# A change to a kernel

A Trainium2 kernel in raw Bass. Each change is traced through the code before it is run; then its result is given, and at the end why.

## The inputs

From the reference program:

~~~python
kernel_name = 'mk_xattn_ffn_d1_seqx_r4_aff8f9'
~~~

The reference program's inputs, by name, type and shape:

~~~text
x: float32 [4, 512, 512]
ctx_1024: float32 [4, 512, 256]
fside_BxSx2_0: float32 [4, 512, 2]
L0_xattn_Wq: float32 [512, 512]
L0_xattn_Wkv: float32 [256, 1024]
L0_xattn_Wout: float32 [512, 512]
L0_xattn_bout: float32 [512]
L0_ffn_w_fc: float32 [2048, 512]
L0_ffn_w_proj: float32 [512, 2048]
~~~

## The kernel

This version passes the check below. Parts that the changes do not touch are left out, as marked.

~~~python
import math
from contextlib import ExitStack
import concourse.bass as bass
from concourse import mybir
F32 = mybir.dt.float32
F32R = mybir.dt.float32r
BF16 = mybir.dt.bfloat16
F16 = mybir.dt.float16
ACT = mybir.ActivationFunctionType
ALU = mybir.AluOpType
AX = mybir.AxisListType
P = 128
BATCH, SEQ, DIM, CTX = 4, 512, 512, 256
HEADS, HEAD = 32, 16
FFN = 4 * DIM
TILES = BATCH * SEQ // P
CHUNKS = SEQ // P
KX, KC = DIM // P, CTX // P
GH = 4
HG = HEADS // GH
GROUPS = BATCH * HG
# ... lines 22 to 28 stand in the diff
Q_B = 128.0
ROUNDER = 1.5 * 2.0 ** 23
TWO_PI_HIGH = 6.28125
TWO_PI_LOW = 2 * math.pi - TWO_PI_HIGH
PI_BELOW = 3.1415925
# ... lines 34 to 40 stand in the diff
HALF = FFN // 2
X1_SLOTS, H_SLOTS, U_SLOTS = 5, 4, 3
SUMS = 2 * GH * SEQ // P
def need(eng, semaphore, value):
    if value > 0:
        eng.wait_ge(semaphore, value)
class Region:
    def __init__(self, tensor):
        self.tensor, self.used = tensor, 0
    def take(self, words, dt=F32):
        flat = self.tensor[:, self.used:self.used + words]
        self.used += words
        return flat if dt == F32 else flat.bitcast(dt)
class Memory:
    def __init__(self, nc, stack):
        def sb(name, shape, dt):
            return stack.enter_context(nc.sbuf_tensor(name, shape, dt))
        self.ident = sb("ident", [P, P], F32)
        self.ternary_words = sb("ternary_words", [P, GROUPS * DIM // 2], F32)
        self.stack_words = sb("stack_words", [P, 2 * STACK_SLOTS * GH * SEQ // 2], F32)
        self.probs_words = sb("probs_words", [P, CHUNKS * GH * SEQ], F32)
        self.attn_words = sb("attn_words", [P, BATCH * KX * SEQ], F32)
        self.wT = self.ternary_words[:].bitcast(F16).rearrange("p (n d) -> p n d", d=DIM)
        half = STACK_SLOTS * GH * SEQ // 2
# ... lines 65 to 70 stand in the diff
        f32r = lambda where, name, n, width: [where.enter_context(nc.sbuf_tensor(f"{name}_{part}", [P, n, width], F32R))[:]
                                              for part in ("high", "low")]
        with ExitStack() as under_values:
            self.wout_parts = f32r(under_values, "wout", KX, DIM)
            mixT_even = f32r(under_values, "mixT_even", KX, P)
        self.v_words = sb("v_words", [P, GROUPS * CHUNKS * GW], F32)
        self.v_all = self.v_words[:].rearrange("p (g c e) -> p g c e", c=CHUNKS, e=GW)
        with ExitStack() as early:
            self.wq_sb, self.wk_sb, self.wv_sb = (
                f32r(early, name, n, DIM) for name, n in (("wq", KX), ("wk", KC), ("wv", KC)))
            self.xT, self.ctxT = f32r(early, "xT", 2, DIM), f32r(early, "ctxT", 2, CTX)
        with ExitStack() as under_raw:
            under_raw.enter_context(nc.sbuf_tensor("ahead_of_raw", [P, 6 * DIM], F32))
            self.mixT = [mixT_even, f32r(under_raw, "mixT_odd", KX, P)]
        self.late_words = sb("late_words", [P, 22 * DIM], F32)
        self.banks = stack.enter_context(nc.psum_tensor("banks", [P, 8, SEQ], F32))
        self.q_parts = nc.dram_tensor("q_parts", [GROUPS, PARTS, GW, SEQ], BF16).ap()
        self.k_parts = nc.dram_tensor("k_parts", [GROUPS, PARTS, GW, SEQ], BF16).ap()
        self.o_rows = nc.dram_tensor("o_rows", [GROUPS, P, SEQ], F32).ap()
        self.inverse_rows = nc.dram_tensor("inverse_rows", [PAIRS, 2 * GH, SEQ], F32).ap()
        self.sb = sb
class Project:
    def __init__(self, nc, mem, sem):
        self.nc, self.mem = nc, mem
        low, high = Region(mem.probs_words), Region(mem.attn_words)
        blocks = lambda words, n: words.rearrange("p (k d) -> p k d", k=n)
        self.wq_raw = blocks(low.take(KX * DIM), KX)
# ... lines 98 to 106 left out
        self.parts = tables.take(2 * 2 * PARTS * KX * P, BF16).rearrange(
            "p (i s t k r) -> p i s t k r", i=2, s=2, t=PARTS, k=KX)
# ... lines 109 to 113 left out
        sb = mem.sb
        self.abs_sums = sb("abs_sums", [P, 2, TILES], F32)
        self.abs_sum = sb("abs_sum", [P, 2], F32)
        self.gamma_eps = sb("gamma_eps", [P, 2], F32)
# ... lines 118 to 123 stand in the diff
        self.rstd = sb("rstd", [P, 2, 3], F32)
        banks = mem.banks
        self.xT_bank, self.ctxT_bank, self.v_bank = banks[:, 0], banks[:, 1, 0:CTX], banks[:, 2]
        self.in_bank = [banks[:, 3], banks[:, 4]]
# ... lines 128 to 131 left out
        self.piece_of_w_loaded = [sem(f"piece_of_w_loaded_{k}") for k in range(KX)]
        self.pos_turned = sem("pos_turned")
        self.row_ones_set = sem("row_ones_set")
# ... lines 135 to 137 left out
        self.parts_stored = [sem(f"parts_stored_{i}") for i in range(2)]
        self.w_high_ready = sem("w_high_ready")
        self.piece_ready = [sem(f"piece_ready_by_{engine}") for engine in ("act", "pool")]
# ... lines 141 to 173 left out
    def wq_high(self, k):
        return self.piece_ready[k % 2], k // 2 + 1 + k % 2
    def wq_low(self, k):
        return (self.w_low_ready, KC + 2 + k) if k < KX - 1 else (self.piece_ready[1], 4)
    def part_now(self, n, s, part):
        half = n % 2
        return self.parts[:, n % 4 // 2, s, part, :, half * P:(half + 1) * P]
# ... lines 181 to 188 left out
    def load_first(self, sp, x, ctx, pos, wq, wkv):
# ... lines 190 to 194 left out
        sp.dma_start(self.wv_raw, wkv_rows[:, :, DIM:2 * DIM]).then_inc(self.w_loaded["wv"], DMA)
        for k in range(KX):
            sp.dma_start(self.wq_raw[:, k], wq[k * P:(k + 1) * P]).then_inc(self.piece_of_w_loaded[k], DMA)
        self.load_x(sp, x, 1)
# ... lines 199 to 206 stand in the diff
        sp.dma_start(self.ffn_piece[:, i, 0], w_fc.rearrange("(o p) d -> o p d", p=P)[n]
                     ).then_inc(self.piece_loaded[i], DMA)
        sp.dma_start(self.ffn_piece[:, i, 1], w_proj.rearrange("(o p) d -> o p d", p=P)[n // 4, :, i * DIM:(i + 1) * DIM]
                     ).then_inc(self.piece_loaded[i], DMA)
    def store_parts(self, sp, n):
        pair = n % 4 // 2
        views = [where.rearrange("(b k g) t e c -> b g t e k c", b=BATCH, k=KX)
                 for where in (self.mem.k_parts, self.mem.q_parts)]
        done = [self.first_done, self.second_done, self.third_done]
        for s, part in ((0, 0), (0, 1), (1, 0), (0, 2), (1, 1), (1, 2)):
            sp.wait_ge(done[part][s], n + 1)
            for g in range(2):
                sp.dma_start(views[s][n // 4, g, part, :, :, pair * 2 * P:(pair + 1) * 2 * P],
                             self.parts[g * GW:(g + 1) * GW, pair, s, part]).then_inc(self.parts_stored[pair], DMA)
    def turn_positions(self, pe):
        pe.wait_ge(self.w_loaded["pos"], DMA)
        for a in range(AXES):
            mm = self.nc.tensor.transpose(self.pos_bank[:, a], self.pos_rows[:, :, a], self.mem.ident[0:TILES, 0:TILES])
        mm.then_inc(self.pos_turned, 1)
    def turn_ctx(self, pe, n):
        pe.wait_ge(self.ctx_loaded[n % INPUT_SLOTS], (n // INPUT_SLOTS + 1) * DMA)
        need(pe, self.ctx_low_ready, n)
        for k in range(KC):
            mm = self.nc.tensor.transpose(self.ctxT_bank[:, k * P:(k + 1) * P],
                                          self.ctx_sb[:, n % INPUT_SLOTS, k * P:(k + 1) * P], self.mem.ident[:])
        mm.then_inc(self.ctx_turned, 1)
    def turn_x(self, pe, n):
        pe.wait_ge(self.xn_ready, n + 1)
        need(pe, self.x_low_ready, n)
        for k in range(KX):
            mm = self.nc.tensor.transpose(self.xT_bank[:, k * P:(k + 1) * P], self.xn[:, n % 2, k * P:(k + 1) * P],
                                          self.mem.ident[:])
        mm.then_inc(self.x_turned, 1)
    def product(self, pe, out, lhs, slot, rhs, low_ready, done, high=None, low=None, between=None):
        count = rhs[0].shape[1]
        for a, b in ((0, 0), (0, 1), (1, 0)):
# ... lines 243 to 246 left out
            for k in range(count):
# ... lines 248 to 251 left out
                mm = self.nc.tensor.matmul(out, lhs[a][:, slot, k * P:(k + 1) * P], rhs[b][:, k, :],
                                           start=(a + b + k == 0), stop=(a == 1 and k == count - 1))
        mm.then_inc(done, 1)
    def project_k(self, pe, n):
        high = [(self.w_high_ready, 1), (self.piece_ready[1], 1)] if n == 0 else None
# ... lines 257 to 261 left out
    def project_v(self, pe, n):
        high, low = [[(ready, count)] * KC if n == 0 else None
                     for ready, count in ((self.w_high_ready, 2), (self.w_low_ready, KC + 1))]
# ... lines 265 to 267 left out
    def project_q(self, pe, n, between=None):
        high = [self.wq_high(k) for k in range(KX)] if n == 0 else None
        low = [self.wq_low(k) for k in range(KX)] if n == 0 else None
# ... lines 271 to 274 left out
    def turn_rotated(self, pe, n, s):
        pe.wait_ge(self.summed[s], n + 1)
        need(pe, self.rest_done[s], n)
        for k in range(KX):
            mm = self.nc.tensor.transpose(self.turned_bank[s][:, k * P:(k + 1) * P],
                                          self.rotated[s][:, k * P:(k + 1) * P], self.mem.ident[:])
        mm.then_inc(self.turned[s], 1)
# ... lines 282 to 286 left out
    def sum_ffn(self, dve):
        dve.wait_ge(self.piece_summed, 2 * TILES)
        dve.tensor_reduce(self.abs_sum[:], self.abs_sums[:], AX.X, ALU.add).then_inc(self.abs_summed, 1)
# ... lines 290 to 336 left out
    def rope_products(self, dve, n, s):
        by_tile = lambda t: t.rearrange("p (t a) -> p t a", t=TILES)[:, n]
        table = lambda t, w: by_tile(t).unsqueeze(1).unsqueeze(3).to_broadcast([P, HG, w, GH])
        view = lambda t: t.rearrange("p (g d h) -> p g d h", g=HG, h=GH)
        pairs = lambda t, r: t.rearrange("p (g a r h) -> p g a r h", g=HG, r=2, h=GH)[:, :, :, r]
        dve.wait_ge(self.projected[s], n + 1)
        need(dve, self.summed[s], n)
        dve.tensor_tensor(view(self.straight[s]), view(self.in_bank[s]), table(self.cosine, HEAD), ALU.mult)
# ... lines 345 to 347 left out
    def take_first(self, dve, n, s):
# ... lines 349 to 352 left out
        dve.tensor_tensor(self.rest[s].rearrange("p (k c) -> p k c", k=KX),
                          self.turned_bank[s].rearrange("p (k c) -> p k c", k=KX),
# ... lines 355 to 370 left out
    def save_ctx(self, act, n):
# ... lines 372 to 374 left out
        act.copy(self.ctxT[0][:, r], self.ctxT_bank).then_inc(self.ctxT_saved, 1)
    def save_x(self, act, n):
# ... lines 377 to 379 left out
        act.copy(self.xT[0][:, r], self.xT_bank).then_inc(self.xT_saved, 1)
    def weight_high(self, act, loaded, high, raw, ready):
        act.wait_ge(loaded, DMA)
        act.copy(high, raw).then_inc(ready, 1)
    def take_sines(self, act):
        act.wait_ge(self.angles_ready, 1)
        act.activation(self.sine, self.angle[:].rearrange("p t a f -> p (t a f)"), ACT.Sin).then_inc(self.sines_ready, 1)
        act.activation(self.cosine.rearrange("p (t r) -> p t r", r=2),
                       self.shifted.unsqueeze(2).to_broadcast([P, TILES * ANGLES, 2]), ACT.Sin
# ... lines 389 to 395 left out
    def save_v(self, act, n):
        act.wait_ge(self.v_projected, n + 1)
        out = self.mem.v_all.rearrange("p (b g) c e -> p b c g e", b=BATCH)[:, n // CHUNKS, n % CHUNKS]
        act.copy(out, self.v_bank.rearrange("p (g e) -> p g e", g=HG)).then_inc(self.v_saved, 1)
    def first_part(self, act, n, s):
        need(act, self.parts_stored[n % 4 // 2], n // 4 * PAIR_STORES)
        act.wait_ge(self.turned[s], n + 1)
        act.copy(self.part_now(n, s, 0), self.turned_bank[s].rearrange("p (k c) -> p k c", k=KX)
                 ).then_inc(self.first_done[s], 1)
    def second_part(self, act, n, s):
        act.wait_ge(self.rest_done[s], n + 1)
        act.copy(self.part_now(n, s, 1), self.rest[s].rearrange("p (k c) -> p k c", k=KX)
# ... lines 408 to 414 left out
        mem = self.mem
# ... lines 416 to 423 left out
    def weight_low_too(self, pool, ready, low, raw, high):
        pool.wait_ge(*ready)
        pool.tensor_tensor(low, raw, high.bitcast(F32), ALU.subtract).then_inc(self.piece_ready[1], 1)
# ... lines 427 to 442 left out
    def last_part(self, pool, n, s):
        pool.wait_ge(self.second_done[s], n + 1)
        pool.tensor_tensor(self.part_now(n, s, 2), self.rest[s].rearrange("p (k c) -> p k c", k=KX),
                           self.part_now(n, s, 1), ALU.subtract).then_inc(self.third_done[s], 1)
class Attend:
    EARLY = 2
    SINGLES = EARLY * GH * CHUNKS
# ... lines 450 to 455 stand in the diff
        self.probs = mem.probs_words[:].rearrange("p (c h q) -> p c h q", c=CHUNKS, h=GH)
        self.attnT = mem.attn_words[:].rearrange("p (i q) -> p i q", q=SEQ)
        late = Region(mem.late_words)
        slots = lambda words, n: words.rearrange("p (s q) -> p s q", s=n)
        self.o_ring = slots(late.take(O_SLOTS * SEQ), O_SLOTS)
        self.numer = slots(late.take(2 * SEQ), 2)
        self.inverse = slots(late.take(2 * SEQ), 2)
        self.raw = slots(late.take(2 * DIM), 2)
        self.v_ones = late.take(2 * CHUNKS * GH * 2 * HEAD).rearrange("p (s c h e) -> p s c h e", s=2, c=CHUNKS, h=GH)
# ... lines 465 to 470 stand in the diff
        self.neg_max = sb("neg_max", [P, 2, GH * CHUNKS], F32)
        self.max_parts = sb("max_parts", [P, 2, P], BF16)
        self.max_rows = sb("max_rows", [P, 2, P], BF16)
        self.score_slot = [banks[:, 0:2], banks[:, 2:4]]
        self.early_bank = banks[:, 7]
        self.pv_bank = banks[:, 7]
        self.st_bank = [banks[:, 4 + i] for i in range(self.ST_BANKS)]
        self.stacks_loaded = [sem(f"stacks_loaded_{i}") for i in range(STACK_SLOTS)]
        self.max_loaded = [sem(f"max_loaded_{i}") for i in range(STACK_SLOTS)]
# ... lines 480 to 484 left out
        self.o_stored = [sem(f"o_stored_{i}") for i in range(O_SLOTS)]
        self.sums_loaded = [sem(f"sums_loaded_{i}") for i in range(2)]
        self.rows_set = sem("rows_set")
        self.scores_ready = sem("scores_ready")
        self.scores_read = sem("scores_read")
        self.early_ready = sem("early_ready")
# ... lines 491 to 494 left out
        self.st_ready = sem("st_ready")
        self.exp_done = sem("exp_done")
        self.pv_done = sem("pv_done")
        self.o_saved = sem("o_saved")
# ... lines 499 to 504 left out
    def early_of(self, s):
        at = s - self.FIRST_STEP
        if not 0 <= at < len(self.PER_STEP):
# ... lines 508 to 526 stand in the diff
        if g >= 2:
            sp.wait_ge(self.max_loaded[(g - 2) % STACK_SLOTS], ((g - 2) // STACK_SLOTS + 1) * DMA)
# ... lines 529 to 535 stand in the diff
        need(sp, self.ternary_ready, n - 1)
        if n % 2 == 0:
            sp.dma_start(self.raw[:, 0], w_fc.rearrange("(i h p) d -> h i p d", h=2, p=P)[half, n // 4]
                         ).then_inc(self.raw_loaded[0], DMA)
        else:
            sp.dma_start(self.raw[:, 1].rearrange("p (r c) -> p r c", r=2),
                         w_proj.rearrange("(h r p) (i c) -> h i p r c", h=2, p=P, c=2 * P)[half, n // 4]
                         ).then_inc(self.raw_loaded[1], DMA)
    def turn_weight(self, sp, n):
        sp.wait_ge(self.ternary_ready, n + 1)
        sp.dma_start_transpose(self.mem.wT[:, n].rearrange("p (k r) -> p k r", k=KX), self.ternary[:, n % 2]
                               ).then_inc(self.wT_turned[n % 2], DMA)
    def store_sums(self, sp, g):
        sp.wait_ge(self.o_saved, g + 1)
        sp.dma_start(self.mem.o_rows[g], self.o_ring[:, g % O_SLOTS]).then_inc(self.o_stored[g % O_SLOTS], DMA)
    def load_sums(self, sp, pair):
        r = pair % 2
        for g in (2 * pair, 2 * pair + 1):
            sp.wait_ge(self.o_stored[g % O_SLOTS], (g // O_SLOTS + 1) * DMA)
        need(sp, self.inverse_stored[r], pair // 2 * DMA)
        heads = self.mem.o_rows[2 * pair:2 * pair + 2].rearrange("g (j t d) q -> t d (g j) q", t=2, d=HEAD)
        sp.dma_start(self.sums[:, r], heads[1, 0].rearrange("h (x y) -> h x y", y=SUMS)
                     ).then_inc(self.sums_loaded[r], DMA)
    def store_inverse(self, sp, pair):
        sp.wait_ge(self.inverted, pair + 1)
        sp.dma_start(self.mem.inverse_rows[pair].rearrange("h (x y) -> (h x) y", y=SUMS), self.sums[:, pair % 2]
                     ).then_inc(self.inverse_stored[pair % 2], DMA)
    def load_quotients(self, sp, pair):
        r = pair % 2
        sp.wait_ge(self.inverse_stored[r], (pair // 2 + 1) * DMA)
        need(sp, self.divided, pair - 1)
        rows = self.mem.o_rows[2 * pair:2 * pair + 2].rearrange("g (j t d) q -> t (g j) d q", t=2, d=HEAD)
        sp.dma_start(self.numer[:, r], rows[0]).then_inc(self.inverse_loaded[r], DMA)
        sp.dma_start(self.inverse[:, r], self.mem.inverse_rows[pair].unsqueeze(1).to_broadcast([2 * GH, HEAD, SEQ])
                     ).then_inc(self.inverse_loaded[r], DMA)
    def pack_sums(self, sp, s):
        if 0 <= s - 4 < GROUPS:
            self.store_sums(sp, s - 4)
        if s % 2 == 0 and 0 <= s - 6 < GROUPS:
            self.load_sums(sp, (s - 6) // 2)
        if s % 2 == 0 and 0 <= s - 8 < GROUPS:
# ... lines 577 to 586 stand in the diff
        if g == self.EARLY and j == 1:
# ... lines 588 to 618 stand in the diff
        if c == 0:
            pe.wait_ge(self.v_staged, g + 1)
            if g < 2:
                pe.wait_ge(self.pads_ready, g + 2)
# ... lines 623 to 625 left out
            need(pe, self.o_saved, g)
        for j in range(GH):
            mm = self.nc.tensor.matmul(self.pv_bank[32 * j:32 * j + 32], self.v_ones[:, g % 2, c, j, :],
                                       self.probs[:, c, j, :], start=(c == 0), stop=(c == CHUNKS - 1))
        mm.then_inc(self.pv_done, 1)
    def keep_running(self, pe, bank, count):
        for i in range(count):
            self.nc.tensor.matmul(bank, self.mem.k_stack[0:STACK, 0, 0, 0:P], self.mem.q_stack[0:STACK, 0, 0, :],
                                  start=True, stop=True)
    def begin(self, pe):
        self.scores(pe, self.EARLY, 0)
        self.scores(pe, self.EARLY, 1)
        pe.wait_ge(self.prj.multiplied[1], TILES)
        self.keep_running(pe, self.st_bank[0], 4)
        self.scores_turned(pe, 0, 0)
        self.scores_turned(pe, 0, 1)
# ... lines 642 to 652 stand in the diff
                self.scores_turned(pe, turned, 4 * c + 2)
            if c == 0 and before >= 0:
                self.weigh_v(pe, before, CHUNKS - 1)
            if c > 0 and 0 <= turned < GROUPS:
# ... lines 657 to 664 stand in the diff
        g, at = i // (GH * CHUNKS), i % (GH * CHUNKS)
        dve.wait_ge(self.early_ready, i + 1)
        dve.tensor_reduce(self.maxima[:, g, at:at + 1], self.early_bank, AX.X, ALU.max).then_inc(self.early_read, 1)
    def row_maxima(self, dve, g, j):
# ... lines 669 to 684 stand in the diff
        if head == 0:
            need(act, self.pv_done, (g - 1) * CHUNKS + c + 1)
        act.activation(self.probs[:, c, head, :], self.st_bank[(g * 16 + k) % self.ST_BANKS], ACT.Exp,
                       scale=1 / math.sqrt(HEAD)).then_inc(self.exp_done, 1)
    def split_maxima(self, pool, g):
        r, half = g % 2, GH * CHUNKS
        if g < self.EARLY:
            pool.wait_ge(self.early_read, (g + 1) * GH * CHUNKS)
        else:
            pool.wait_ge(self.scores_read, (g + 1 - self.EARLY) * 2 * GH)
        pool.tensor_scalar(self.neg_max[:, r], self.maxima[:, r], -1.0, None, ALU.mult).then_inc(self.neg_ready, 1)
        need(pool, self.max_turned[r], g // 2 * DMA)
        pool.wait_ge(self.neg_ready, g + 1)
        pool.tensor_scalar(self.max_parts[:, r, 0:half], self.neg_max[:, r], 1.0, None, ALU.mult
                           ).then_inc(self.high_ready, 1)
        pool.wait_ge(self.high_ready, g + 1)
        pool.tensor_tensor(self.max_parts[:, r, half:2 * half], self.neg_max[:, r], self.max_parts[:, r, 0:half],
# ... lines 702 to 715 left out
    def set_pads(self, pool, slot):
        pool.memset(self.v_ones[:, slot, :, :, HEAD:2 * HEAD], 1.0).then_inc(self.pads_ready, 1)
    def stage_v(self, pool, g):
        need(pool, self.pv_done, (g - 1) * CHUNKS)
        pool.tensor_copy(self.v_ones[:, g % 2, :, :, 0:HEAD],
                         self.mem.v_all[:, g].rearrange("p c (h d) -> p c h d", h=GH)).then_inc(self.v_staged, 1)
    def divide(self, pool, pair):
        pool.wait_ge(self.inverse_loaded[pair % 2], (pair // 2 + 1) * 2 * DMA)
        pool.tensor_tensor(self.attnT[:, pair], self.numer[:, pair % 2], self.inverse[:, pair % 2], ALU.mult
                           ).then_inc(self.divided, 1)
class Rows:
    LOW_BY_WOUT = 2 + 2 * KX
    def __init__(self, nc, mem, att, sem):
        self.nc, self.mem, self.att, self.prj = nc, mem, att, att.prj
        sb, late, banks = mem.sb, att.late, mem.banks
        blocks = lambda words, n: words.rearrange("p (k d) -> p k d", k=n)
        self.x1 = [late.take(DIM) for i in range(X1_SLOTS - 1)]
        self.u_parts = late.take(2 * DIM, F16).rearrange("p (s t c) -> p s t c", s=2, t=2)
        self.uT = late.take(U_SLOTS * DIM, F16).rearrange("p (s i r) -> p s i r", s=U_SLOTS, r=P)
        self.wout_parts, self.mixT = mem.wout_parts, mem.mixT
        self.wout_raw = blocks(mem.v_words[:, 2 * KX * DIM:3 * KX * DIM], KX)
        values = Region(mem.v_words)
        values.take(2 * KX * DIM + 2 * DIM)
# ... lines 739 to 743 left out
        self.x1.append(late.take(DIM))
        self.half_max = late.take(2)
        self.h = mem.probs_words[:].rearrange("p (s c) -> p s c", s=H_SLOTS)
        stacks = Region(mem.stack_words)
        self.h_parts = stacks.take(2 * FFN, F16).rearrange("p (s t c) -> p s t c", s=2, t=2)
        self.hT = stacks.take(2 * FFN, F16).rearrange("p (s t k r) -> p s t k r", s=2, t=2, r=P)
        self.fcT = mem.wT.rearrange("p (o q w) (k c) -> p w k o q c", q=4, w=2, k=KX)[:, 0]
# ... lines 751 to 767 left out
        self.h_turned = [[sem(f"h_turned_{slot}_{part}") for part in range(2)] for slot in range(2)]
        self.last_turned = [[sem(f"last_turned_{part}_{half}") for half in range(2)] for part in range(2)]
# ... lines 770 to 802 left out
    def load_bias(self, sp, bout):
        sp.wait_ge(self.prj.w_low_ready, self.LOW_BY_WOUT)
        sp.dma_start(self.bout_sb, bout.rearrange("(a d) -> a d", a=1).to_broadcast([P, DIM])
                     ).then_inc(self.bout_loaded, DMA)
    def load_weight(self, sp, wout, k):
        sp.wait_ge(self.att.v_staged, 3 * HG)
        sp.dma_start(self.wout_raw[:, k], wout[k * P:(k + 1) * P]).then_inc(self.prj.piece_of_w_loaded[k], DMA)
    def load_x(self, sp, x, n):
        if n < 2:
            sp.wait_ge(self.att.v_staged, 3 * HG + HG // 2)
# ... lines 813 to 820 left out
    def turn_h(self, sp, n, part):
        r = n % 2
        if part == 0:
# ... lines 824 to 827 left out
        sp.dma_start_transpose(self.hT[:, r, part], self.h_parts[:, r, part]).then_inc(self.h_turned[r][part], DMA)
    def turn_last(self, sp, part, half):
        n, k = TILES - 1, FFN // P // 2
        r, done = n % 2, self.h_first if part == 0 else self.parts_ready
        sp.wait_ge(done, n + 1 + half)
        if part + half == 0:
            need(sp, self.proj_ready, n - 1)
        sp.dma_start_transpose(self.hT[:, r, part, half * k:(half + 1) * k], self.h_parts[:, r, part, half * HALF:(half + 1) * HALF]
                               ).then_inc(self.last_turned[part][half], DMA)
# ... lines 837 to 840 left out
    def mix_third(self, pe, i):
        n, (a, b) = i // 3, ((0, 0), (0, 1), (1, 0))[i % 3]
        if i % 3 == 0:
            pe.wait_ge(self.mixT_high, n + 1)
            if n == 0:
                pe.wait_ge(self.prj.w_low_ready, self.LOW_BY_WOUT)
                pe.wait_ge(self.att.scores_read, (GROUPS - self.att.EARLY) * 2 * GH)
# ... lines 848 to 850 left out
        for k in range(KX):
            mm = self.nc.tensor.matmul(self.y_bank[n % 2], self.mixT[n % 2][a][:, k], self.wout_parts[b][:, k, :],
                                       start=(a + b + k == 0), stop=(a == 1 and k == KX - 1))
        if a == 1:
            mm.then_inc(self.mix_ready, 1)
# ... lines 856 to 858 left out
    def expand(self, pe, n, o):
# ... lines 860 to 866 left out
        for k in range(KX):
            for part in range(2):
                mm = self.nc.tensor.matmul(self.fc_bank[o], self.uT[:, n % U_SLOTS, part * KX + k],
                                           self.fcT[:, k, o], start=(k + part == 0), stop=(k == KX - 1 and part == 1))
        mm.then_inc(self.fc_ready, 1)
    def contract(self, pe, n):
        r = n % 2
        if n == 1:
            pe.wait_ge(self.att.o_saved, GROUPS)
        need(pe, self.y_ready, n - 1)
        for part in range(2):
            if n < TILES - 1:
                pe.wait_ge(self.h_turned[r][part], (n // 2 + 1) * DMA)
            for k in range(FFN // P):
                if n == TILES - 1 and k % (HALF // P) == 0:
                    pe.wait_ge(self.last_turned[part][k // (HALF // P)], DMA)
                mm = self.nc.tensor.matmul(self.proj_bank[r], self.hT[:, r, part, k], self.projT[:, k // 2, k % 2],
                                           start=(k + part == 0), stop=(part == 1 and k == FFN // P - 1))
        mm.then_inc(self.proj_ready, 1)
# ... lines 886 to 898 left out
    def quantise_u(self, dve, n):
# ... lines 900 to 903 left out
        dve.tensor_reduce(now(0), self.centred[:, r], AX.X, ALU.max, apply_absolute_value=True).then_inc(self.u_step, 1)
# ... lines 905 to 941 left out
    def clip_h(self, dve, n):
# ... lines 943 to 946 left out
        dve.tensor_reduce(scale(0), now, AX.X, ALU.max, apply_absolute_value=True).then_inc(self.h_step, 1)
# ... lines 948 to 968 left out
    def halves(self, n):
        return [self.h[:, n % H_SLOTS, half * HALF:(half + 1) * HALF] for half in range(2)]
    def clip_last(self, dve):
# ... lines 972 to 975 left out
        for half in range(2):
            dve.wait_ge(self.h_centred, n + 1 + half)
            dve.tensor_reduce(self.half_max[:, half:half + 1], halves[half], AX.X, ALU.max, apply_absolute_value=True
# ... lines 979 to 987 left out
        for half in range(2):
            dve.tensor_scalar(halves[half], halves[half], scale(2), Q_B, ALU.mult, ALU.min).then_inc(self.last_clipped, 1)
            dve.wait_ge(self.last_clipped, 1 + half)
            dve.tensor_scalar(self.h_parts[:, r, 0, half * HALF:(half + 1) * HALF], halves[half], -Q_B, None, ALU.max
                              ).then_inc(self.h_first, 1)
    def split_last(self, dve):
# ... lines 994 to 997 left out
        for half in range(2):
            part = self.h_parts[:, r, :, half * HALF:(half + 1) * HALF]
            dve.wait_ge(self.h_first, n + 1 + half)
            dve.scalar_tensor_tensor(part[:, 1], halves[half], -Q_B, part[:, 0], ALU.max, ALU.subtract
# ... lines 1002 to 1015 left out
    def weight_high(self, act, k):
        act.wait_ge(self.prj.piece_of_w_loaded[k], 2 * DMA)
        act.copy(self.wout_parts[0][:, k], self.wout_raw[:, k]).then_inc(self.prj.w_high_ready, 1)
    def turned_rows(self, n):
        return self.att.attnT[:, n // CHUNKS * KX:(n // CHUNKS + 1) * KX, n % CHUNKS * P:(n % CHUNKS + 1) * P]
    def mix_high(self, act, n):
# ... lines 1022 to 1025 left out
        act.wait_ge(self.att.divided, (n // CHUNKS + 1) * KX)
        need(act, self.mix_ready, n - 1)
        act.copy(self.mixT[n % 2][0], self.turned_rows(n)).then_inc(self.mixT_high, 1)
# ... lines 1029 to 1082 left out
def xattn_ffn(nc, x, ctx, pos, wq, wkv, wout, bout, w_fc, w_proj, out):
    with ExitStack() as stack:
        def sem(name):
            return stack.enter_context(nc.semaphore(name))
        mem = Memory(nc, stack)
        prj = Project(nc, mem, sem)
        att = Attend(nc, mem, prj, sem)
        prj.att = att
# ... lines 1091 to 1096 stand in the diff
            prj.load_first(sp, x, ctx, pos, wq, wkv)
            prj.set_rows(sp, att.rows_set)
            prj.load_ctx(sp, ctx, 2)
            prj.load_x(sp, x, 2)
            for s in range(TILES + 6):
# ... lines 1102 to 1104 left out
                if within(s - 2, TILES):
                    prj.load_piece(sp, w_fc, w_proj, s - 2)
                if s == TILES + 4:
                    sp.wait_ge(prj.projected[1], TILES)
                    att.load_weight(sp, w_fc, w_proj, 0)
                    att.load_weight(sp, w_fc, w_proj, 1)
# ... lines 1111 to 1118 stand in the diff
            att.load_max(sp, 1)
            for s in range(GROUPS + 3):
# ... lines 1121 to 1137 stand in the diff
                    att.turn_weight(sp, s - 2)
                if s == GROUPS - 1:
                    rows.load_bias(sp, bout)
                if GROUPS - 6 <= s < GROUPS - 2:
                    rows.load_weight(sp, wout, s - GROUPS + 6)
# ... lines 1143 to 1148 left out
            for s in range(TILES + 3):
# ... lines 1150 to 1157 left out
                if s == TILES:
                    for part, half in ((0, 0), (0, 1), (1, 0), (1, 1)):
                        rows.turn_last(sp, part, half)
# ... lines 1161 to 1167 left out
        def _(pe):
# ... lines 1169 to 1202 left out
            att.keep_running(pe, att.early_bank, 6)
# ... lines 1204 to 1206 left out
            rows.mix_third(pe, 2 * CHUNKS)
# ... lines 1208 to 1216 left out
        def _(dve):
            plain = lambda t: t.rearrange("p k (g d h) -> p (k g) d h", h=GH, d=HEAD)
            order = lambda t: t.rearrange("p k (g h d) -> p (k g) d h", h=GH, d=HEAD)
# ... lines 1220 to 1222 left out
            for k in range(KC):
                prj.weight_low(dve, ((prj.w_high_ready, 1), (prj.piece_ready[1], 1))[k], plain(one(prj.wk_sb[1], k)),
# ... lines 1225 to 1232 left out
            for k in range(KX - 1):
                prj.weight_low(dve, prj.wq_high(k), plain(one(prj.wq_sb[1], k)),
                               order(one(prj.wq_raw, k)), plain(one(prj.wq_sb[0], k)))
# ... lines 1236 to 1261 left out
            prj.sum_ffn(dve)
            att.row_maxima(dve, 2, 0)
            prj.take_first(dve, TILES - 1, 1)
            for s in range(2, GROUPS):
# ... lines 1266 to 1287 stand in the diff
                if within(s - 3, TILES) and s != TILES:
                    rows.finish(dve, s - 3)
                if 3 <= s + 2 < TILES:
                    rows.add_residual(dve, s + 2)
# ... lines 1292 to 1308 left out
        def _(act):
            plain = lambda t: t.rearrange("p k (g d h) -> p (k g) d h", h=GH, d=HEAD)
            order = lambda t: t.rearrange("p k (g h d) -> p (k g) d h", h=GH, d=HEAD)
# ... lines 1312 to 1319 left out
            prj.weight_high(act, prj.piece_of_w_loaded[0], plain(one(prj.wq_sb[0], 0)), order(one(prj.wq_raw, 0)),
                            prj.piece_ready[0])
# ... lines 1322 to 1324 left out
            prj.weight_high(act, prj.piece_of_w_loaded[2], plain(one(prj.wq_sb[0], 2)), order(one(prj.wq_raw, 2)),
                            prj.piece_ready[0])
# ... lines 1327 to 1347 left out
                    prj.second_part(act, s - 4, 1)
                if s == TILES + 2:
                    act.preload_act_table(ACT.Exp)
            for s in range(2, GROUPS + 3):
# ... lines 1352 to 1357 stand in the diff
                        rows.weight_high(act, 2 * (s - GROUPS + 4) + 1)
                    if k == 12 and s == GROUPS - 2:
                        rows.mix_high(act, 0)
                    if k == 10 and s == GROUPS:
# ... lines 1362 to 1383 left out
        def _(pool):
# ... lines 1385 to 1388 left out
            pool.memset(prj.row_ones.bitcast(mybir.dt.uint32), 0x3F803F80).then_inc(prj.row_ones_set, 1)
            pool.memset(mem.half_power[:], -0.5).then_inc(prj.power_set, 1)
            pool.memset(prj.ones[:], 1.0).then_inc(prj.ones_ready, 1)
            pool.memset(att.max_parts[:, :, 2 * GH * CHUNKS:P], 0.0).then_inc(att.pads_ready, 1)
# ... lines 1393 to 1395 left out
            plain = lambda t, k: t[:, k:k + 1].rearrange("p k (g d h) -> p (k g) d h", h=GH, d=HEAD)
            order = lambda t, k: t[:, k:k + 1].rearrange("p k (g h d) -> p (k g) d h", h=GH, d=HEAD)
            prj.weight_high_too(pool, prj.w_loaded["wk"], plain(prj.wk_sb[0], 1), order(prj.wk_raw, 1), prj.piece_ready[1])
            prj.spread(pool, 0)
            for k in (1, 3):
                prj.weight_high_too(pool, prj.piece_of_w_loaded[k], plain(prj.wq_sb[0], k), order(prj.wq_raw, k),
                                    prj.piece_ready[1])
            prj.spread(pool, 1)
            prj.weight_low_too(pool, (prj.piece_ready[1], 3), plain(prj.wq_sb[1], KX - 1), order(prj.wq_raw, KX - 1),
# ... lines 1405 to 1410 stand in the diff
                    prj.sum_products(pool, s - 4, 1)
                    prj.last_part(pool, s - 4, 0)
                if s < TILES:
# ... lines 1414 to 1478 left out
_OUTS = [((BATCH, SEQ, DIM), "float32")]
# ... lines 1480 to 1497 left out
~~~

## The check

Each version is built for the chip and then run in the instruction-level simulator with its race detector on. The run must end, and the outputs must be finite and agree with the reference within bounds. A version can fail by a data race, a semaphore race, a deadlock, NaN or inf, wrong values, a read of memory that it has not written, or a refusal by the build. The simulator fills memory that was never written with NaN and refuses most reads of bytes that still belong to an earlier tile.

## Change 1, to the kernel above

~~~diff
--- before.py
+++ after.py
@@ -22,7 +22,10 @@
 PAIRS = GROUPS // 2
 GW = GH * HEAD
 PARTS = 3
-STACK = 6 * HEAD
+MAIN = 3 * HEAD
+HALF_ROWS = 64
+MAX_ROW = HALF_ROWS + MAIN
+STACK = MAX_ROW + 2
 AXES, FREQS = 2, 4
 ANGLES = AXES * FREQS
 LN_EPS, FFN_EPS = 1e-5, 1e-6
@@ -34,7 +37,8 @@
 DMA = 16
 PAIR_STORES = DMA * 2 * 2 * PARTS
 STACK_SLOTS = 4
-STACK_LOADS = DMA * 7
+STACK_PAIRS = 3
+STACK_LOADS = DMA * (7 + 8)
 INPUT_SLOTS = 4
 QUARTERS = FFN // DIM
 O_SLOTS = 2
@@ -65,6 +69,7 @@
         stacks = [self.stack_words[:, i * half:(i + 1) * half].bitcast(BF16).rearrange("p (s h c) -> p s h c", h=GH, c=SEQ)
                   for i in range(2)]
         self.q_stack, self.k_stack = stacks
+        self.both_stacks = self.stack_words[:].bitcast(BF16).rearrange("p (n h c) -> p n h c", h=GH, c=SEQ)
         self.gammas = sb("gammas", [P, 2], F32)
         self.limits = sb("limits", [P, 2, 2], F32)
         self.half_power = sb("half_power", [P, 1], F32)
@@ -118,6 +123,7 @@
         self.ones = sb("ones", [P, P], F32)
         self.pos_rows = self.rotated[1][0:TILES, 0:P * AXES].rearrange("t (p a) -> t p a", a=AXES)
         self.row_ones = self.rotated[0][0:2, 0:SEQ // 2]
+        self.row_zeros = self.wq_raw[0:HEAD, KX - 1]
         self.angle = sb("angle", [P, TILES, AXES, FREQS], F32)
         self.stats = sb("project_stats", [P, 2, 6], F32)
         self.moments = sb("project_moments", [P, 2, 2], F32)
@@ -199,8 +205,13 @@
         self.load_ctx(sp, ctx, 1)
     def set_rows(self, sp, rows_set):
         sp.wait_ge(self.row_ones_set, 1)
-        sp.dma_start(self.mem.k_stack[STACK:STACK + 2].bitcast(F32).rearrange("p s h (r c) -> p (s h r) c", c=SEQ // 2),
+        sp.dma_start(self.mem.k_stack[MAX_ROW:MAX_ROW + 2].bitcast(F32).rearrange("p s h (r c) -> p (s h r) c", c=SEQ // 2),
                      self.row_ones.unsqueeze(1).to_broadcast([2, STACK_SLOTS * GH, SEQ // 2])).then_inc(rows_set, DMA)
+    def clear_rows(self, sp, rows_set):
+        sp.wait_ge(self.row_ones_set, 2)
+        for first, heads in ((STACK - 2 - HEAD, slice(0, 2)), (0, slice(2, 4))):
+            sp.dma_start(self.mem.both_stacks[first:first + HEAD, :, heads].rearrange("p n h c -> p n (h c)").bitcast(F32),
+                         self.row_zeros.unsqueeze(1).to_broadcast([HEAD, 2 * STACK_SLOTS, SEQ])).then_inc(rows_set, DMA)
     def load_piece(self, sp, w_fc, w_proj, n):
         i = n % INPUT_SLOTS
         need(sp, self.piece_summed, (n - INPUT_SLOTS + 1) * 2)
@@ -450,6 +461,9 @@
     FIRST_STEP = 9
     PER_STEP = (2, 3, 3, 3, 3, 4, 4, 4, 3, 3)
     ST_BANKS = 3
+    LEAD = 2
+    Q_RUNS = (((0, 0, 1), (1, 0, 3), (4, 1, 1), (5, 0, 1)), ((0, 0, 3), (3, 0, 1), (4, 0, 2)))
+    K_RUNS = (((0, 0, 2), (2, 0, 1), (3, 0, 3)), ((0, 2, 1), (1, 1, 1), (2, 0, 1), (3, 0, 2), (5, 0, 1)))
     def __init__(self, nc, mem, prj, sem):
         self.nc, self.mem, self.prj = nc, mem, prj
         sb, banks = mem.sb, mem.banks
@@ -465,6 +479,8 @@
         self.below = late.take(DIM // 2, F16)
         self.ternary = slots(late.take(DIM, F16), 2)
         assert late.used == 8 * DIM + 2 * DIM + DIM // 2 + DIM
+        self.late_stacks = late.tensor[:, late.used:late.used + 2 * 2 * GH * SEQ // 2].bitcast(BF16).rearrange(
+            "p (t s h c) -> p t s h c", t=2, s=2, h=GH)
         self.late = late
         self.sums = sb("sums", [P, 2, SUMS], F32)
         self.maxima = sb("maxima", [P, 2, GH * CHUNKS], F32)
@@ -508,19 +524,35 @@
             return []
         first = sum(self.PER_STEP[:at])
         return list(range(first, first + self.PER_STEP[at]))
-    def load_stacks(self, sp, g):
-        mem, slot = self.mem, g % STACK_SLOTS
-        for pair in range(2):
-            sp.wait_ge(self.prj.parts_stored[pair], PAIR_STORES * (g // HG + 1))
-        need(sp, self.st_ready, (g - STACK_SLOTS + 1) * 16)
-        for stack_sb, where, runs in (
-            (mem.q_stack, mem.q_parts, ((0, 0, 3), (3, 0, 2), (5, 0, 1))),
-            (mem.k_stack, mem.k_parts, ((0, 1, 1), (1, 0, 1), (2, 0, 1), (3, 0, 3))),
-        ):
-            src = where[g].rearrange("t (d h) c -> (t d) (h c)", h=GH)
+    def stack_pair(self, t, pair):
+        r = pair % STACK_PAIRS
+        if r == STACK_PAIRS - 1:
+            return self.late_stacks[:, t]
+        return (self.mem.q_stack, self.mem.k_stack)[t][:, 2 * r:2 * r + 2]
+    def stack(self, t, g):
+        return self.stack_pair(t, g // 2)[:, g % 2]
+    def begin_late_stacks(self, sp):
+        late = self.late_stacks.rearrange("p t s h c -> p (t s) h c")
+        for first, heads in ((MAX_ROW - HEAD, slice(0, 2)), (0, slice(2, 4))):
+            rows = slice(first, first + HEAD)
+            sp.dma_start(late[rows, :, heads].rearrange("p n h c -> p n (h c)"),
+                         self.mem.k_stack[rows, :, heads].rearrange("p n h c -> p n (h c)")).then_inc(self.rows_set, DMA)
+        rows = slice(MAX_ROW, MAX_ROW + 2)
+        sp.dma_start(self.late_stacks[rows, 1].rearrange("p s h c -> p (s h) c"),
+                     self.mem.k_stack[rows, 0:2].rearrange("p s h c -> p (s h) c")).then_inc(self.rows_set, DMA)
+    def load_stacks(self, sp, pair, half):
+        mem, g = self.mem, 2 * pair
+        for i in range(2):
+            sp.wait_ge(self.prj.parts_stored[i], PAIR_STORES * (g // HG + 1))
+        need(sp, self.st_ready, (g - 2 * STACK_PAIRS + 2) * 16)
+        for t, where, runs in ((0, mem.q_parts, self.Q_RUNS[half]), (1, mem.k_parts, self.K_RUNS[half])):
+            src = where[g:g + 2].rearrange("g t (d h) c -> (t d) g (h c)", h=GH)
             for to, part, count in runs:
-                sp.dma_start(stack_sb[to * HEAD:(to + count) * HEAD, slot].rearrange("p h c -> p (h c)"),
-                             src[part * HEAD:(part + count) * HEAD]).then_inc(self.stacks_loaded[slot], DMA)
+                row = (to + half) * HEAD
+                sp.dma_start(self.stack_pair(t, pair)[row:row + count * HEAD, :, 2 * half:2 * half + 2].rearrange(
+                                 "p s h c -> p s (h c)"),
+                             src[part * HEAD:(part + count) * HEAD, :, half * 2 * SEQ:(half + 1) * 2 * SEQ]
+                             ).then_inc(self.stacks_loaded[pair % STACK_PAIRS], DMA)
     def turn_max(self, sp, g):
         sp.wait_ge(self.split_ready, g + 1)
         sp.wait_ge(self.pads_ready, 1)
@@ -529,7 +561,7 @@
         sp.dma_start_transpose(self.max_rows[:, g % 2], self.max_parts[:, g % 2]).then_inc(self.max_turned[g % 2], DMA)
     def load_max(self, sp, g):
         sp.wait_ge(self.max_turned[g % 2], (g // 2 + 1) * DMA)
-        sp.dma_start(self.mem.q_stack[STACK:STACK + 2, g % STACK_SLOTS].rearrange("p h (c q) -> p (h c) q", c=CHUNKS),
+        sp.dma_start(self.stack(0, g)[MAX_ROW:MAX_ROW + 2].rearrange("p h (c q) -> p (h c) q", c=CHUNKS),
                      self.max_rows[0:2 * GH * CHUNKS, g % 2]).then_inc(self.max_loaded[g % STACK_SLOTS], DMA)
     def load_weight(self, sp, w_fc, w_proj, n):
         half = n % 4 // 2
@@ -577,10 +609,16 @@
             self.store_inverse(sp, (s - 8) // 2)
         if s % 2 == 1 and 0 <= s - 9 < GROUPS:
             self.load_quotients(sp, (s - 9) // 2)
+    def wait_stacks(self, pe, g):
+        pe.wait_ge(self.stacks_loaded[g // 2 % STACK_PAIRS], (g // 2 // STACK_PAIRS + 1) * STACK_LOADS)
+    def main_product(self, out, g, head, c):
+        first = head // 2 * HALF_ROWS
+        rows = slice(first, first + MAIN)
+        return self.nc.tensor.matmul(out, self.stack(0, g)[rows, head, c * P:(c + 1) * P], self.stack(1, g)[rows, head, :],
+                                     start=True, stop=True)
     def scores(self, pe, g, j):
-        head, slot = j // 2, g % STACK_SLOTS
         if j == 0:
-            pe.wait_ge(self.stacks_loaded[slot], (g // STACK_SLOTS + 1) * STACK_LOADS)
+            self.wait_stacks(pe, g)
         if g == self.EARLY and j == 0:
             pe.wait_ge(self.prj.x_low_ready, TILES)
             pe.wait_ge(self.prj.ctx_low_ready, TILES)
@@ -588,31 +626,32 @@
             pe.wait_ge(self.prj.v_saved, TILES)
             pe.wait_ge(self.prj.multiplied[0], TILES)
         need(pe, self.scores_read, (g - self.EARLY) * 2 * GH + j - 1)
-        for i in range(2):
-            c = j % 2 * 2 + i
-            mm = self.nc.tensor.matmul(self.score_slot[j % 2][:, i],
-                                       self.mem.q_stack[0:STACK, slot, head, c * P:(c + 1) * P],
-                                       self.mem.k_stack[0:STACK, slot, head, :], start=True, stop=True)
+        for half in range(2):
+            mm = self.main_product(self.score_slot[j % 2][:, half], g, j // CHUNKS + 2 * half, j % CHUNKS)
         mm.then_inc(self.scores_ready, 1)
+    def scores_ahead(self, pe, i):
+        if i // (2 * GH) < GROUPS:
+            self.scores(pe, i // (2 * GH), i % (2 * GH))
     def early_scores(self, pe, i):
         g, head, c = i // (GH * CHUNKS), i // CHUNKS % GH, i % CHUNKS
-        if i % (GH * CHUNKS) == 0:
-            pe.wait_ge(self.stacks_loaded[g], STACK_LOADS)
+        if i == 0:
+            self.wait_stacks(pe, g)
         need(pe, self.early_read, i)
-        self.nc.tensor.matmul(self.early_bank, self.mem.q_stack[0:STACK, g, head, c * P:(c + 1) * P],
-                              self.mem.k_stack[0:STACK, g, head, :], start=True, stop=True).then_inc(self.early_ready, 1)
+        self.main_product(self.early_bank, g, head, c).then_inc(self.early_ready, 1)
     def scores_turned(self, pe, g, k):
         c, head, slot = k // GH, k % GH, g % STACK_SLOTS
         if k == 0:
             if g == 0:
-                pe.wait_ge(self.rows_set, DMA)
+                pe.wait_ge(self.rows_set, 3 * DMA)
+            if g == 2 * (STACK_PAIRS - 1):
+                pe.wait_ge(self.rows_set, 6 * DMA)
             pe.wait_ge(self.max_loaded[slot], (g // STACK_SLOTS + 1) * DMA)
         if g == 0 and k < 3:
             pe.wait_ge(*((self.prj.multiplied[1], TILES), (self.prj.rest_done[0], TILES), (self.prj.rest_done[1], TILES))[k])
         need(pe, self.exp_done, g * 16 + k + 1 - self.ST_BANKS)
         self.nc.tensor.matmul(self.st_bank[(g * 16 + k) % self.ST_BANKS],
-                              self.mem.k_stack[0:STACK + 2, slot, head, c * P:(c + 1) * P],
-                              self.mem.q_stack[0:STACK + 2, slot, head, :], start=True, stop=True
+                              self.stack(1, g)[0:STACK, head, c * P:(c + 1) * P],
+                              self.stack(0, g)[0:STACK, head, :], start=True, stop=True
                               ).then_inc(self.st_ready, 1)
     def weigh_v(self, pe, g, c):
         pe.wait_ge(self.exp_done, g * 16 + GH * (c + 1))
@@ -642,11 +681,11 @@
     def tensor_step(self, pe, s, rows_meanwhile=None):
         turned, before = s - 2, s - 3
         for c in range(CHUNKS):
-            begun = s == self.EARLY and c == 0
+            begun, ahead = s == self.EARLY and c == 0, s * 2 * GH + 2 * c + self.LEAD
             if 0 <= turned < GROUPS and not begun:
                 self.scores_turned(pe, turned, 4 * c)
-            if s < GROUPS and not begun:
-                self.scores(pe, s, 2 * c)
+            if not begun:
+                self.scores_ahead(pe, ahead)
             if 0 <= turned < GROUPS and not begun:
                 self.scores_turned(pe, turned, 4 * c + 1)
             if 0 <= turned < GROUPS:
@@ -657,8 +696,9 @@
                 self.weigh_v(pe, turned, c - 1)
             if 0 <= turned < GROUPS:
                 self.scores_turned(pe, turned, 4 * c + 3)
-            if s < GROUPS and not begun:
-                self.scores(pe, s, 2 * c + 1)
+            if begun:
+                self.scores_ahead(pe, ahead)
+            self.scores_ahead(pe, ahead + 1)
             if rows_meanwhile and 0 <= turned < GROUPS:
                 rows_meanwhile(pe, (s - GROUPS) * CHUNKS + c)
     def early_maxima(self, dve, i):
@@ -669,16 +709,16 @@
         dve.wait_ge(self.scores_ready, (g - self.EARLY) * 2 * GH + j + 1)
         if j == 0:
             need(dve, self.split_ready, g - 1)
-        dve.tensor_reduce(self.maxima[:, g % 2, 2 * j:2 * j + 2], self.score_slot[j % 2], AX.X, ALU.max
+        dve.tensor_reduce(self.maxima[:, g % 2].rearrange("p (x i) -> p x i", x=2)[:, :, j], self.score_slot[j % 2], AX.X, ALU.max
                           ).then_inc(self.scores_read, 1)
     def invert_sums(self, dve, pair):
         r = pair % 2
         dve.wait_ge(self.sums_loaded[r], (pair // 2 + 1) * DMA)
         dve.reciprocal(self.sums[:, r], self.sums[:, r]).then_inc(self.inverted, 1)
-    def save_sums(self, dve, g):
-        need(dve, self.o_stored[g % O_SLOTS], g // O_SLOTS * DMA)
-        dve.wait_ge(self.pv_done, (g + 1) * CHUNKS)
-        dve.tensor_copy(self.o_ring[:, g % O_SLOTS], self.pv_bank).then_inc(self.o_saved, 1)
+    def save_sums(self, act, g):
+        need(act, self.o_stored[g % O_SLOTS], g // O_SLOTS * DMA)
+        act.wait_ge(self.pv_done, (g + 1) * CHUNKS)
+        act.copy(self.o_ring[:, g % O_SLOTS], self.pv_bank).then_inc(self.o_saved, 1)
     def exponentials(self, act, g, k):
         c, head = k // GH, k % GH
         act.wait_ge(self.st_ready, g * 16 + k + 1)
@@ -1091,6 +1131,7 @@
         rows = Rows(nc, mem, att, sem)
         filled, pads_set = sem("filled"), sem("pads_set")
         within = lambda n, count: 0 <= n < count
+        EARLY_LOADS = {8: (0, (0, 1)), 12: (1, (0,)), 14: (1, (1,))}
         block = stack.enter_context(nc.Block())
         @block.sync
         def _(sp):
@@ -1111,8 +1152,11 @@
                     att.turn_max(sp, 1)
                 if within(s - 5, TILES) and (s - 5) % 2 == 1:
                     prj.store_parts(sp, s - 5)
-                if s in (8, 10, 13, 15):
-                    att.load_stacks(sp, (8, 10, 13, 15).index(s))
+                if s == 4:
+                    prj.clear_rows(sp, att.rows_set)
+                if s in EARLY_LOADS:
+                    for half in EARLY_LOADS[s][1]:
+                        att.load_stacks(sp, EARLY_LOADS[s][0], half)
                 if s == TILES + 3:
                     att.turn_max(sp, 0)
                     att.load_max(sp, 0)
@@ -1121,17 +1165,20 @@
                 if s == 2:
                     for pair in range(2):
                         sp.wait_ge(prj.parts_stored[pair], PAIR_STORES * BATCH)
+                if s == 2:
+                    att.begin_late_stacks(sp)
+                    att.load_stacks(sp, STACK_PAIRS - 1, 0)
                 if s == 3:
-                    att.load_stacks(sp, STACK_SLOTS)
-                    att.turn_max(sp, 2)
-                    att.load_max(sp, 2)
-                if 3 <= s - 2 < GROUPS:
+                    att.load_stacks(sp, STACK_PAIRS - 1, 1)
+                if 4 <= s < GROUPS + 2:
                     att.turn_max(sp, s - 2)
-                if STACK_SLOTS < s < GROUPS:
-                    att.load_stacks(sp, s)
-                if 3 <= s - 2 < GROUPS:
+                if s >= 3 and s % 2 == 1 and 2 <= s < GROUPS:
+                    att.load_weight(sp, w_fc, w_proj, s)
+                if 2 * STACK_PAIRS <= s + 1 < GROUPS:
+                    att.load_stacks(sp, (s + 1) // 2, (s + 1) % 2)
+                if 4 <= s < GROUPS + 2:
                     att.load_max(sp, s - 2)
-                if 2 <= s < GROUPS:
+                if s % 2 == 0 and 2 <= s < GROUPS:
                     att.load_weight(sp, w_fc, w_proj, s)
                 att.pack_sums(sp, s)
                 if within(s - 2, GROUPS):
@@ -1266,22 +1313,17 @@
                 for j in range(1 if s == 2 else 0, 2 * GH):
                     if j == 2 and s == 2:
                         prj.read_totals(dve)
-                    if j == 1 and s >= 3:
-                        att.save_sums(dve, s - 3)
                     if j == 4 and s >= 7 and s % 2 == 1:
                         att.invert_sums(dve, (s - 7) // 2)
                     att.row_maxima(dve, s, j)
-            att.save_sums(dve, GROUPS - 3)
             dve.wait_ge(prj.gamma_step, 5)
             rows.add_residual(dve, 0)
             rows.quantise_u(dve, 0)
-            att.save_sums(dve, GROUPS - 2)
             att.invert_sums(dve, PAIRS - 3)
             rows.second_u(dve, 0)
             rows.add_residual(dve, 1)
             rows.quantise_u(dve, 1)
             rows.second_u(dve, 1)
-            att.save_sums(dve, GROUPS - 1)
             att.invert_sums(dve, PAIRS - 2)
             rows.add_residual(dve, 2)
             for s in range(TILES + 3):
@@ -1352,6 +1394,8 @@
                 for k in range(2 if s == 2 else 0, 16):
                     if within(s - 2, GROUPS):
                         att.exponentials(act, s - 2, k)
+                    if k == 2 and s >= 3:
+                        att.save_sums(act, s - 3)
                     if k == 6 and GROUPS - 4 <= s < GROUPS - 2:
                         rows.weight_high(act, 2 * (s - GROUPS + 4))
                     if k == 10 and GROUPS - 4 <= s < GROUPS - 2:
@@ -1405,6 +1449,8 @@
                                plain(prj.wq_sb[0], KX - 1))
             prj.spread(pool, 2)
             pool.wait_ge(att.rows_set, DMA)
+            pool.wait_ge(prj.piece_ready[1], 4)
+            pool.memset(prj.row_zeros, 0.0).then_inc(prj.row_ones_set, 1)
             prj.sum_products(pool, 0, 0)
             for s in range(3, TILES + 4):
                 if within(s - 4, TILES):
~~~

### Trace

1. Hunks in diff order.
 - Constants: MAIN=48, HALF_ROWS=64, MAX_ROW=112, STACK=114; STACK_PAIRS=3, STACK_LOADS=16*15=240.
 - `both_stacks` views all of `stack_words`; `row_zeros` is `wq_raw[0:16, 3]`.
 - `set_rows` moves to rows 112-113; `clear_rows` is new, with two DMAs on `rows_set`.
 - Attend: LEAD, run tables, `late_stacks` (4096 words of `late_words`), `stack_pair`, `begin_late_stacks` (three DMAs on `rows_set`), `load_stacks` by pair and half, `load_max` to row 112.
 - PE: `main_product` over 48 rows, new score order, `rows_set` waits 48 and 96, scores issued two ahead.
 - `row_maxima` writes a strided output; `save_sums` moves from DVE to ACT.
 - SP schedule, DVE removals, ACT insertion, Pool `memset` of `row_zeros`.

2. Row contents. Half 0 (heads 0,1), blocks 0..5: Q_RUNS give parts 0,0,1,2,1,0 and K_RUNS give 0,1,0,0,1,2. The products are 00,01,10,20,11,02. Main rows 0..47 hold 00,01,10, and rows 96..111 need zeros. Half 1 is shifted by one block: q 0,1,2,0,0,1 against k 2,1,0,0,1,0 in blocks 1..6, so blocks 4..6 (rows 64..111) hold 00,01,10 and rows 0..15 need zeros. `clear_rows` clears from STACK-2-HEAD=96 for heads 0:2 and from 0 for heads 2:4, which matches. DMAs per pair: half 0 has 4+3, half 1 has 3+5, so 15*16=240 agrees with STACK_LOADS.

3. Are the new matmuls legal? Operands start at partition 0 or 64 with 48 rows, and both operands start alike. The two row tiles of one `scores` call write `score_slot[j%2][:, half]`, i.e. different banks. The Trainium skill's PSUM page forbids different row tiles in one bank at once; early scores all use bank 7, but each waits `early_read` >= i. Closed.

4. Maxima columns: `"p (x i) -> p x i", x=2` at j gives column half*8+j. Head is j//4+2*half and c is j%4, so head*4+c is the same number. Early maxima use the same index. Closed.

5. Score order. `begin` issues 16 and 17; step 2, c=0 gives ahead=18 and 19; step 31, c=2 gives 254 and 255; c=3 gives 256, which is skipped. Each index is issued once. `need(pe, self.scores_read, (g-2)*8+j-1)` covers slot reuse two back.

6. Can PE block on the lead? At step 5, c=3, scores(6,0) waits for pair 3. SP at s=5 loads half 0 after st_ready >= (6-6+2)*16=32 (groups 0,1, turned in steps 2,3); s=6 loads half 1 after `turn_max(4)`, which needs group 4 scores (last index 39, issued in step 4). The s=5 tail stores group 1, saved by ACT in step 4. No cycle appears in the printed lines. `load_max(g)` follows that st_ready wait on SP, so row 112 of the slot last used by g-6 is free.

7. `save_sums` on ACT at k==2 of step s waits pv_done (s-2)*4. PE issues weigh_v(s-3,3) after scores_turned(s-2,2), which needs no later exponential. weigh_v(s-2,0) at c=1 then finds o_saved. The loop's last s=34 saves group 31. Closed.

8. `row_zeros`: the memset waits `piece_ready[1]` 4 (wk high, pieces 1 and 3 high, piece 3 low), the Pool reads of piece 3. `clear_rows` waits `row_ones_set` 2. ACT later overwrites these bytes as probs c=0, head 3, after st_ready from a PE that waited `rows_set` 48. Closed.

9. `late_stacks` space: late.used=5888 words, end 9984, below 11264. The bytes overlay wk low, wv and xT. SP at s==2 has all parts stored, so the q and k projections are over; PE order between project_v(15) and the last turn is left out. Rows' x1 starts at the same 5888. The last late pair is 14 (groups 28,29), last read at PE step 31. DVE no longer waits pv_done for group 29, but the mix thirds come after step 31 in PE order; `add_residual`'s wait is left out. No fault is shown here.

10. `begin_late_stacks` sources. It reads `self.mem.k_stack[rows, :, heads]` for rows 96..111 (heads 0:2) and 0..15 (heads 2:4), and rows 112-113 of slots 0:2. Rows 112-113 came from `set_rows`: Pool waits `rows_set` 16 before its memset, and SP waits `row_ones_set` 2 in `clear_rows`, so that write is ordered before SP. The zero rows came from the two `clear_rows` DMAs. Which wait on SP covers their completion?

11. Completion of those DMAs shows in `rows_set` reaching 48. Its printed waiters are Pool at 16 (before the clears can start) and PE at 48 in `scores_turned(0,0)`, then PE at 96. `begin_late_stacks` has no wait. Does SP learn of 48 through another engine? Before it, SP waits parts_stored (all tiles), split_ready and max_turned for groups 0 and 1, projected[1]. parts_stored needs the parts of tile 15, from rest_done and turned; `scores_turned(0,0)` itself waits multiplied[1] TILES. split_ready 1 and 2 come from early scores. No printed line shows one that follows PE's wait on 48.

12. Does queue order help, since both DMAs are SP's? The Trainium skill's DMA page says that a DMA reading bytes an earlier DMA writes can see stale data even on the same engine and queue; only the completion semaphore orders them. So no printed wait on `rows_set` orders the first two copies, which read the zero rows, after the clears, although in time the clears probably landed long before.

13. The same gap touches the semaphore: PE's wait for 48 counts increments of the clears, while the three copies add to `rows_set` with no printed SP wait for its 48. Different increments could meet that wait if nothing else orders the copies behind it. In time, the copies' increments follow their own reads, so the data access is met first.

14. Ranking: a likely unordered read of `k_stack` zero rows by `begin_late_stacks` comes first, a data race in SBUF; a likely `rows_set` semaphore race comes second from the same gap. Numbers would likely be right in a run without the detector. Remaining doubt: left-out SP lines, or a detector that orders DMAs of one queue. The forecast is a data race.

Verdict before the run: it fails with a data race (chance of passing: 27 in 100).

### Result

The version failed with a data race.

~~~text
RaceCondition: Single-core race (core 0)
READ(stack_words) without proper synchronization with prior op WRITE(stack_words) that updates max_loaded_0 to 16, but this READ only waited on max_loaded_0 >= 0. The prior op is SDMA packets on HWDGE queue of SP (qSPDynamicHW) engines 0,1 (#189 on engine 0).
Prior Instruction I-332 :  SP DMACopy wait:S[max_turned_0]>=16 out=[dt.bfloat16@stack_words_set+1835008:[[16384, 2], [128, 16], [1, 128]]] in=[dt.bfloat16@max_rows_set:[[256, 32], [1, 1], [1, 128]]] queue=qSPDynamicHW mode=Copy oob_is_err=True cce_op=AluOpType.bypass single_packet=False ant_dge_precooked=False  update:S[max_loaded_0]+=16
Current Instruction I-2330 :  PE Matmult wait:S[q_multiplied]>=16 out=[dt.float32@banks_set+2048:[[4096, 128], [1, 512]]] in=[dt.bfloat16@stack_words_set:[[16384, 114], [1, 512]], dt.bfloat16@stack_words_set+8192:[[16384, 114], [1, 128]]] start_tensor_calc=True stop_tensor_calc=True tile_size=(128, 128) tile_position=(0, 0) 
~~~

## Trying a fix

The write is `load_max(sp, 0)`: offset 1835008 is 112 × 16384, so rows 112 and 113. The read is a PE matmul over 114 rows into `banks_set+2048`, bank 4, right after `q_multiplied` >= 16. In `begin` that is `keep_running(pe, self.st_bank[0], 4)`, issued before `scores_turned(0, 0)` waits for `max_loaded[0]`. Its operands stop at `STACK`, which the change raised from 96 rows below the maxima to 114 including them. A repair must keep these filler products on loaded rows; `MAIN` does, and an earlier max wait would remove the overlap. The patch also takes up the trace's step 10: `begin_late_stacks` waits for `rows_set` 48, as a precaution.

~~~diff
--- before.py
+++ after.py
@@ -533,4 +533,5 @@
         return self.stack_pair(t, g // 2)[:, g % 2]
     def begin_late_stacks(self, sp):
+        sp.wait_ge(self.rows_set, 3 * DMA)
         late = self.late_stacks.rearrange("p t s h c -> p (t s) h c")
         for first, heads in ((MAX_ROW - HEAD, slice(0, 2)), (0, slice(2, 4))):
@@ -670,5 +671,5 @@
     def keep_running(self, pe, bank, count):
         for i in range(count):
-            self.nc.tensor.matmul(bank, self.mem.k_stack[0:STACK, 0, 0, 0:P], self.mem.q_stack[0:STACK, 0, 0, :],
+            self.nc.tensor.matmul(bank, self.mem.k_stack[0:MAIN, 0, 0, 0:P], self.mem.q_stack[0:MAIN, 0, 0, :],
                                   start=True, stop=True)
     def begin(self, pe):
~~~

The filler products then read only rows 0 to 47 of slot 0, loaded before the early scores, and their results are not used. The new SP wait needs only `set_rows` and `clear_rows`, both issued earlier on SP, so it closes no cycle, and the three copies still bring `rows_set` to 96. The risk left is a second fault in the overlay of `late_stacks` or in left-out lines around `save_sums`; it weighs moderately. Chance of passing: 77 in 100.

The patched version passed the check.

The run confirms that both hunks together pass; it does not prove the wait in `begin_late_stacks` necessary for the check, and the patched version was not run on a chip. The `MAIN` limit cures the fault itself and gives up nothing of the change. It also narrows the other printed call, `att.keep_running(pe, att.early_bank, 6)`, whose place among the loads rests on left-out lines. The added wait by itself orders the copies after the clears.

## Why change 1 failed

The rule is in the message: a read of bytes that another queue writes must be ordered against that write: the reader waits for the write's completion, or the writer waits for the read, directly or through another engine. Before the change the old `STACK` protected these lines: the helper read loaded rows and `load_max` wrote above them.

By the code the reported race would not harm a chip: the products are discarded, since `scores_turned(0, 0)` overwrites the bank with `start=True`, and a read does not disturb the DMA. Not run.

The trace in hindsight. The forecast of a data race held, but with a wrong cause: the trace blamed `begin_late_stacks` and never examined `keep_running`.

Steps 10 to 12 decided it. Step 14's "comes first" is false: the race reported is `keep_running`'s read in `begin`. Step 13's "the data access is met first" ranked only the trace's own two suspects, and the result does not test it.

Steps 10 and 12 do not prove a hazard on a chip: a left-out line can order the copies after the clears. The added wait by itself settles it, and with it step 13's question: an increment ordered after the increments that a `wait_ge` counts is safe. Steps 9 and 11 leaned partly on left-out lines. Step 11 cites the wait on `multiplied[1]`, which does not place `rest_done` before `scores_turned(0,0)`: `scores_turned` waits for `rest_done` only at `k` = 1 and 2. Its conclusion asks less, namely that no printed line shows an SP wait that depends on that call.

To carry over. When a change redefines a shared constant such as a row count, check every use of it outside the diff, warm-up matmuls included, for rows the new value adds and for the wait on whoever writes them.
